# Rework of the kernel's closing output block: the last six scatter groups get separate PSUM banks, and one group's accumulation moves from the Vector engine to the Scalar and Pool engines

A Trainium2 kernel in raw Bass, reviewed for correctness before it was run.

## The reference

~~~python
import numpy as np
import jax
import jax.numpy as jnp
def _softmax(x, axis=-1):
    return jax.nn.softmax(x, axis=axis)
def _gelu(x):
    return jax.nn.gelu(x, approximate=True)
def _silu(x):
    return jax.nn.silu(x)
def _sigmoid(x):
    return jax.nn.sigmoid(x)
def _layernorm(x, axis=-1, eps=1e-05):
    m = jnp.mean(x, axis=axis, keepdims=True)
    v = jnp.var(x, axis=axis, keepdims=True)
    return (x - m) / jnp.sqrt(v + eps)
def _scatter_add(tgt, idx, src, axis=0):
    return tgt.at[idx].add(src)
def _segment_sum(src, seg, n):
    return jax.ops.segment_sum(src, seg, n)
kernel_name = 'mk_gps_d1_gnn_r8_0fdfbe'
def setup_inputs(seed: int=0):
    np.random.seed(seed)
    _w = jnp.asarray
    def _rec_inputs():
        import jax
        import jax.numpy as jnp
        _gk = jax.random.key(seed)
        x = -0.0005963 + 1.001 * jax.random.normal(jax.random.fold_in(_gk, 1), (384, 1024), jnp.float32)
        src = jax.random.randint(jax.random.fold_in(_gk, 2), (12288,), 0, 384, jnp.int32)
        dst = jax.random.randint(jax.random.fold_in(_gk, 3), (12288,), 0, 384, jnp.int32)
        _o = jnp.argsort(dst, stable=True)
        src = src[_o]
        dst = dst[_o]
        edge_type_5 = jax.random.randint(jax.random.fold_in(_gk, 12), (12288,), 0, 5, jnp.int32)
        return (x, src, dst, edge_type_5)
    x, src, dst, edge_type_5 = _rec_inputs()
    def _L0_gnn_setup():
        import jax, jax.numpy as jnp
        import numpy as np
        N = 384
        E = 12288
        IN_F = 1024
        OUT_F = 1024
        H = 16
        D = OUT_F // H
        NUM_ETYPES = 4
        def _build_mask(edge_index, edge_type, edge_type_weights, dtype):
            src, dst = (edge_index[0], edge_index[1])
            w = jax.nn.softplus(edge_type_weights)
            mask = jnp.full((N, N), -jnp.inf, dtype=dtype)
            mask = mask.at[src, dst].set(w[edge_type - 1])
            diag = jnp.diagonal(mask)
            idx = jnp.arange(N)
            mask = mask.at[idx, idx].set(jnp.where(jnp.isneginf(diag), w[3], diag))
            return mask
        key = jax.random.key(seed)
        ks = jax.random.split(key, 20)
        p = lambda k, shape: jax.random.normal(k, shape, dtype=jnp.float32) * 0.02
        return {'x': jax.random.normal(ks[0], (N, IN_F), dtype=jnp.float32), 'edge_index': jax.random.randint(ks[1], (2, E), 0, N), 'edge_type': jax.random.randint(ks[2], (E,), 1, NUM_ETYPES + 1), 'edge_type_weights': jnp.ones((NUM_ETYPES,), jnp.float32) + 0.1 * jax.random.normal(ks[3], (NUM_ETYPES,), dtype=jnp.float32), 'wq': p(ks[4], (OUT_F, IN_F)), 'bq': p(ks[5], (OUT_F,)), 'wk': p(ks[6], (OUT_F, IN_F)), 'bk': p(ks[7], (OUT_F,)), 'wv': p(ks[8], (OUT_F, IN_F)), 'bv': p(ks[9], (OUT_F,)), 'wiq': p(ks[10], (OUT_F, OUT_F)), 'biq': p(ks[11], (OUT_F,)), 'wik': p(ks[12], (OUT_F, OUT_F)), 'bik': p(ks[13], (OUT_F,)), 'wiv': p(ks[14], (OUT_F, OUT_F)), 'biv': p(ks[15], (OUT_F,)), 'wo': p(ks[16], (OUT_F, OUT_F)), 'bo': p(ks[17], (OUT_F,))}
    _L0_gnn_all = _L0_gnn_setup()
    _L0_gnn_in = {k: v for k, v in _L0_gnn_all.items() if k in ('edge_type_weights', 'wq', 'bq', 'wk', 'bk', 'wv', 'bv', 'wiq', 'biq', 'wik', 'bik', 'wiv', 'biv', 'wo', 'bo')}
    del _L0_gnn_all
    def _L0_mix_setup():
        import jax, jax.numpy as jnp
        import numpy as np
        NUM_HEADS = 16
        EPS = 1e-06
        def _split_heads(t, h):
            b, s, d = t.shape
            return t.reshape(b, s, h, d // h).transpose(0, 2, 1, 3)
        key = jax.random.key(seed)
        ks = jax.random.split(key, 6)
        b, s, d = (4, 512, 1024)
        scale = 1.0 / np.sqrt(d)
        return {'x': jax.random.normal(ks[0], (b, s, d), dtype=jnp.float32), 'wq': jax.random.normal(ks[1], (d, d), dtype=jnp.float32) * scale, 'wk': jax.random.normal(ks[2], (d, d), dtype=jnp.float32) * scale, 'wv': jax.random.normal(ks[3], (d, d), dtype=jnp.float32) * scale, 'wo': jax.random.normal(ks[4], (d, d), dtype=jnp.float32) * scale, 'bo': jnp.zeros((d,), dtype=jnp.float32)}
    _L0_mix_all = _L0_mix_setup()
    _L0_mix_in = {k: v for k, v in _L0_mix_all.items() if k in ('wq', 'wk', 'wv', 'wo', 'bo')}
    del _L0_mix_all
    def _L0_ffn_setup():
        import jax, jax.numpy as jnp
        import numpy as np
        DMODEL = 1024
        N_EXPERTS = 32
        EXPERT_SIZE = 512
        N_HEADS = 4
        WEIGHT_SCALE = 1.0
        key = jax.random.key(seed)
        k0, k1, k2, k3 = jax.random.split(key, 4)
        x = jax.random.normal(k0, (2, 256, DMODEL), dtype=jnp.float32)
        expert_sel = jax.random.normal(k1, (N_EXPERTS, DMODEL), dtype=jnp.float32) * DMODEL ** (-0.5)
        keys = jax.random.normal(k2, (N_EXPERTS, DMODEL, EXPERT_SIZE), dtype=jnp.float32) * DMODEL ** (-0.5)
        values = jax.random.normal(k3, (N_EXPERTS, EXPERT_SIZE, DMODEL), dtype=jnp.float32) * (N_EXPERTS * EXPERT_SIZE) ** (-0.5)
        return {'x': x, 'expert_sel': expert_sel, 'keys': keys, 'values': values}
    _L0_ffn_all = _L0_ffn_setup()
    _L0_ffn_in = {k: v for k, v in _L0_ffn_all.items() if k in ('expert_sel', 'keys', 'values')}
    del _L0_ffn_all
    return {'x': x, 'src': src, 'dst': dst, 'edge_type_5': edge_type_5, 'L0_gnn_edge_type_weights': _L0_gnn_in['edge_type_weights'], 'L0_gnn_wq': _L0_gnn_in['wq'], 'L0_gnn_bq': _L0_gnn_in['bq'], 'L0_gnn_wk': _L0_gnn_in['wk'], 'L0_gnn_bk': _L0_gnn_in['bk'], 'L0_gnn_wv': _L0_gnn_in['wv'], 'L0_gnn_bv': _L0_gnn_in['bv'], 'L0_gnn_wiq': _L0_gnn_in['wiq'], 'L0_gnn_biq': _L0_gnn_in['biq'], 'L0_gnn_wik': _L0_gnn_in['wik'], 'L0_gnn_bik': _L0_gnn_in['bik'], 'L0_gnn_wiv': _L0_gnn_in['wiv'], 'L0_gnn_biv': _L0_gnn_in['biv'], 'L0_gnn_wo': _L0_gnn_in['wo'], 'L0_gnn_bo': _L0_gnn_in['bo'], 'L0_mix_wq': _L0_mix_in['wq'], 'L0_mix_wk': _L0_mix_in['wk'], 'L0_mix_wv': _L0_mix_in['wv'], 'L0_mix_wo': _L0_mix_in['wo'], 'L0_mix_bo': _L0_mix_in['bo'], 'L0_ffn_expert_sel': _L0_ffn_in['expert_sel'], 'L0_ffn_keys': _L0_ffn_in['keys'], 'L0_ffn_values': _L0_ffn_in['values']}
def reference(x, src, dst, edge_type_5, L0_gnn_edge_type_weights, L0_gnn_wq, L0_gnn_bq, L0_gnn_wk, L0_gnn_bk, L0_gnn_wv, L0_gnn_bv, L0_gnn_wiq, L0_gnn_biq, L0_gnn_wik, L0_gnn_bik, L0_gnn_wiv, L0_gnn_biv, L0_gnn_wo, L0_gnn_bo, L0_mix_wq, L0_mix_wk, L0_mix_wv, L0_mix_wo, L0_mix_bo, L0_ffn_expert_sel, L0_ffn_keys, L0_ffn_values):
    import jax
    import jax.numpy as jnp
    def _L0_gnn_ref(x, edge_index, edge_type, edge_type_weights, wq, bq, wk, bk, wv, bv, wiq, biq, wik, bik, wiv, biv, wo, bo):
        import jax, jax.numpy as jnp
        import numpy as np
        N = 384
        E = 12288
        IN_F = 1024
        OUT_F = 1024
        H = 16
        D = OUT_F // H
        NUM_ETYPES = 4
        def _build_mask(edge_index, edge_type, edge_type_weights, dtype):
            src, dst = (edge_index[0], edge_index[1])
            w = jax.nn.softplus(edge_type_weights)
            mask = jnp.full((N, N), -jnp.inf, dtype=dtype)
            mask = mask.at[src, dst].set(w[edge_type - 1])
            diag = jnp.diagonal(mask)
            idx = jnp.arange(N)
            mask = mask.at[idx, idx].set(jnp.where(jnp.isneginf(diag), w[3], diag))
            return mask
        q = x @ wq.T + bq
        k = x @ wk.T + bk
        v = x @ wv.T + bv
        q2 = (q @ wiq.T + biq).reshape(N, H, D).transpose(1, 0, 2)
        k2 = (k @ wik.T + bik).reshape(N, H, D).transpose(1, 0, 2)
        v2 = (v @ wiv.T + biv).reshape(N, H, D).transpose(1, 0, 2)
        mask = _build_mask(edge_index, edge_type, edge_type_weights, x.dtype)
        scale = 1.0 / np.sqrt(D).astype(np.float32)
        scores = jnp.einsum('hnd,hmd->hnm', q2, k2) * scale + mask[None]
        attn = jax.nn.softmax(scores, axis=-1)
        out = jnp.einsum('hnm,hmd->hnd', attn, v2)
        out = out.transpose(1, 0, 2).reshape(N, OUT_F)
        return out @ wo.T + bo
    def _L0_mix_ref(x, wq, wk, wv, wo, bo):
        import jax, jax.numpy as jnp
        import numpy as np
        NUM_HEADS = 16
        EPS = 1e-06
        def _split_heads(t, h):
            b, s, d = t.shape
            return t.reshape(b, s, h, d // h).transpose(0, 2, 1, 3)
        h = NUM_HEADS
        q = _split_heads(x @ wq.T, h)
        k = _split_heads(x @ wk.T, h)
        v = _split_heads(x @ wv.T, h)
        qf = jax.nn.elu(q) + 1.0
        kf = jax.nn.elu(k) + 1.0
        k_sum = jnp.sum(kf, axis=-2)
        denom = jnp.sum(qf * k_sum[:, :, None, :], axis=-1, keepdims=True) + EPS
        kv = jnp.einsum('bhsd,bhse->bhde', kf, v)
        q_kv = jnp.einsum('bhsd,bhde->bhse', qf, kv)
        out = q_kv / denom
        b, _, s, dh = out.shape
        out = out.transpose(0, 2, 1, 3).reshape(b, s, h * dh)
        return out @ wo.T + bo
    def _L0_ffn_ref(x, expert_sel, keys, values):
        import jax, jax.numpy as jnp
        import numpy as np
        DMODEL = 1024
        N_EXPERTS = 32
        EXPERT_SIZE = 512
        N_HEADS = 4
        WEIGHT_SCALE = 1.0
        B, S, D = x.shape
        xt = x.reshape(-1, D)
        N = xt.shape[0]
        sel_logits = jnp.einsum('nd,ed->ne', xt, expert_sel)
        gates = jax.nn.sigmoid(sel_logits)
        sel_val, sel_idx = jax.lax.top_k(gates, N_HEADS)
        gate_full = jnp.zeros_like(gates).at[jnp.arange(N)[:, None], sel_idx].set(sel_val)
        scores = jax.nn.relu(jnp.einsum('nd,edf->nef', xt, keys))
        scores = scores * gate_full[:, :, None]
        out = jnp.einsum('nef,efv->nv', scores, values)
        return out.reshape(B, S, -1)
    edge_index = jnp.stack([src, dst])
    xn = _layernorm(x, axis=-1)
    x = x + _L0_gnn_ref(xn, edge_index, edge_type_5, L0_gnn_edge_type_weights, L0_gnn_wq, L0_gnn_bq, L0_gnn_wk, L0_gnn_bk, L0_gnn_wv, L0_gnn_bv, L0_gnn_wiq, L0_gnn_biq, L0_gnn_wik, L0_gnn_bik, L0_gnn_wiv, L0_gnn_biv, L0_gnn_wo, L0_gnn_bo) + _L0_mix_ref(xn[None], L0_mix_wq, L0_mix_wk, L0_mix_wv, L0_mix_wo, L0_mix_bo)[0]
    x = x + _L0_ffn_ref(_layernorm(x, axis=-1)[None], L0_ffn_expert_sel, L0_ffn_keys, L0_ffn_values)[0]
    return x
_drawn_inputs = setup_inputs
def setup_inputs(seed=0):
    import zlib
    import numpy as np
    out = dict(_drawn_inputs(seed))
    spreads = {'L0_mix_bo': (0.0, 0.1)}
    factors = {'L0_gnn_edge_type_weights': 3.941,
     'L0_gnn_wq': 2.854,
     'L0_gnn_bq': 8.0,
     'L0_gnn_wk': 2.888,
     'L0_gnn_bk': 64.0,
     'L0_gnn_wiq': 3.92,
     'L0_gnn_biq': 8.0,
     'L0_gnn_wik': 2.929,
     'L0_gnn_bik': 64.0,
     'L0_mix_wq': 3.88,
     'L0_mix_wk': 2.995,
     'L0_gnn_bv': 3.105}
    for name, (base, spread) in spreads.items():
        noise = np.random.default_rng([zlib.crc32(name.encode()), seed]).standard_normal(out[name].shape)
        drawn = base * np.exp(spread * noise) if base else spread * noise
        out[name] = jnp.asarray(drawn.astype(out[name].dtype))
    for name, factor in factors.items():
        out[name] = (out[name] * factor).astype(out[name].dtype)
    return out
~~~

## The kernel before

This version passed the check below.

Parts that the change does not touch are left out, as marked.

~~~python
from contextlib import ExitStack
import concourse.bass as bass
from concourse import mybir
F32 = mybir.dt.float32
FR = mybir.dt.float32r
F16 = mybir.dt.float16
BF = mybir.dt.bfloat16
I32 = mybir.dt.int32
U32 = mybir.dt.uint32
ACT = mybir.ActivationFunctionType
ALU = mybir.AluOpType
AX_X = mybir.AxisListType.X
P = 128
N = 384
NT = N // P
D = 1024
DC = D // P
H = 16
HD = D // H
E = 12288
EC = E // P
LAYERS = EC // 2
GROUPS = [0, 3, 1, 4, 2, 5]
GROUP = 16
FAR_EDGE = 1048576.0
NE = 32
ES = 512
EF = ES // P
TOPK = 4
HALF = 512
LANES = 64
SHARE = 32
WHOLE = NE // 2
FIXED = 8
LATE = NE - 4
SHARES_MAX = 44
TURNS_MAX = 1 + (SHARES_MAX + 3) // 4
SEATS = LATE + 4 * TURNS_MAX + 4
SLOTS = WHOLE + TURNS_MAX + 2
FAR = 4096.0
NOBODY = 2048.0
NEG = -1.0e30
EPS_LN = 1e-5
EPS_MIX = 1e-6
RAW = 4
SUB = 4
RING = 16
PTS = 4
PAIRS = H // 2
EARLY = 8
STEPS = PAIRS * NT
XRING = 19
BLOCK = 4
LEAD = 3
BIAS_PIECES = 4
TABLE_AT = 6
GATE_PARTS = 3
MAGIC = 0x5F3759DF - 0x40000000 - 0x400000
PROJ = [("mq", "F"), ("mk", "T"), ("mv", "T"), ("v", "F"), ("mo", "T"), ("q", "F"), ("v2", "T"),
        ("k", "F"), ("q2", "F"), ("k2", "F"), ("o", "T")]
CHUNKS = 4 * len(PROJ)
SUBS = 2 * CHUNKS
COLS = ["bq", "bk", "bv", "biq", "bik"]
CONSTS_AT = [("ident", P), ("after", P), ("ones", P), ("pair", P), ("iota", N), ("layer", EC), ("own", 2 * NT), ("first", NE)]
N_CONST = 4
N_ROWS = 3
# ... lines 67 to 92 left out
def gps_layer_kernel(nc, x, edges, etw, W, cols, rows, selT, keys, values, C, xt_dram, out):
# ... lines 94 to 96 left out
    with ctx:
        def sb(name, shape, dt):
            return ctx.enter_context(nc.sbuf_tensor(name, shape, dt))
        def sem(name):
            return ctx.enter_context(nc.semaphore(name))
# ... lines 102 to 105 left out
        KB = 1024
        A0, A1, A2, F0, F1, F2 = 0, 24 * KB, 48 * KB, 72 * KB, 84 * KB, 96 * KB
        MASK = 108 * KB + 128
        BIV = MASK + NT * N * 4
        RAW_AT = BIV + 4 * KB
        WH_AT, WL_AT = RAW_AT + 32 * KB, RAW_AT + 48 * KB
# ... lines 112 to 199 left out
        plane = [nc.dram_tensor(f"plane{k}", (N * N, 1), F32).ap() for k in range(2)]
        key_dram = nc.dram_tensor("key_dram", (E, 1), F32).ap()
# ... lines 202 to 222 left out
        banks = ctx.enter_context(nc.psum_tensor("ps", [P, 8, 512], F32))
# ... lines 224 to 295 left out
        s_first = sem("s_first")
        s_in = sem("s_in")
        s_1s = sem("s_1s")
        s_ra = sem("s_ra")
        s_slots = sem("s_slots")
        s_seat = sem("s_seat")
        s_seats = sem("s_seats")
        s_tab = sem("s_tab")
        s_g = [sem("s_g0"), sem("s_g1")]
        s_xT = sem("s_xT")
        s_xa = sem("s_xa")
        s_xd = sem("s_xd")
        s_h = sem("s_h")
        s_hT = sem("s_hT")
        s_he = sem("s_he")
        s_yh = sem("s_yh")
        s_yl = sem("s_yl")
        s_place = sem("s_place")
        s_put = sem("s_put")
        s_add = sem("s_add")
        s_out = sem("s_out")
        s_rv_a = sem("s_rv_a")
        att_units = H * NT
        def nth_split(s):
            return s + 1
        def normed_by(u):
            hp, k = u // 6, u % 6
            return "DVE" if k == 5 else "ACT" if k == 2 and hp % 2 == 0 else "POOL"
        def nth_normed(u):
            return sum(normed_by(v) == normed_by(u) for v in range(u + 1))
        def score_bank(u):
            return u % 4 if u < EARLY else (1, 0, 2, 4, 5, 3)[u % 6]
        def turn_bank(u):
            return ((0, 2, 4, 7, 5, 6) if u < 6 else (1, 0, 4, 5, 6, 3) if u < 6 * (PAIRS - 1) else (6, 3, 4, 5, 6, 3))[u % 6]
        elu_banks = []
        def head_rows(side):
            return slice(HD * side, HD * side + HD)
        def exps(act, u):
            act.wait_ge(s_m, u + 1)
            nc.scalar.activation(sm[:, u % RING, :], sm[:, u % RING, :], ACT.Exp, scale=-1.0, bias=mx[:, 1, u:u + 1],
                                 accum_out=mx[:, 2, u:u + 1]).then_inc(s_e, 1)
        def normed_act(act, u):
            act.wait_ge(s_rv_a, u // 2 + 1)
            nc.scalar.activation(sm[:, u % RING, :], sm[:, u % RING, :], ACT.Copy, scale=mx[:, 3, u:u + 1]).then_inc(s_pa, 1)
        def attention_act(act, split_out):
            def turned_even(hp, k):
# ... lines 342 to 345 left out
                nc.scalar.activation(pT[:, 2 * (hp % 2), :, k // 2 * P:(k // 2 + 1) * P],
                                     ps[turn_bank(u)][:, 0:N].rearrange("p (c n) -> p c n", n=P), ACT.Copy).then_inc(s_pt, 1)
            def pair_hi(hp):
                act.wait_ge(s_pv, hp + 1)
                nc.scalar.activation(mbh[:, hp, :], ps[7][:, 0:N], ACT.Copy).then_inc(s_oh_hi, 1)
            for u in (EARLY - 2, EARLY - 1):
                exps(act, u)
# ... lines 353 to 431 left out
        def attention_pool(pool):
            for i in range(STEPS):
                pool.wait_ge(s_rv_a, i + 1)
                for u in (2 * i, 2 * i + 1):
                    if normed_by(u) != "POOL":
                        continue
                    nc.gpsimd.tensor_scalar(sm[:, u % RING, :], sm[:, u % RING, :], mx[:, 3, u:u + 1], None, ALU.mult).then_inc(s_p, 1)
        def scores(pe, i):
            hp, n, u = i // NT, i % NT, 2 * i
# ... lines 441 to 518 left out
            values_of(PAIRS - 1)
            out_part(6, DC)
        block = ctx.enter_context(nc.Block())
        def bank_filled(eng, j, b):
            if b == j["banks"] - 1 and j["sub_end"] > j["sub"]:
                eng.wait_ge(s_used, j["sub_end"])
            else:
                eng.wait_ge(s_bank, j["signals"] + b + 1)
        def split_early(name):
            k = order.index(name)
            return k + 1 == len(order) or jobs[order[k + 1]]["kind"] is not None
        def load_done(c):
            return 16 * (c // RAW + 1)
        def ring_landed(c, j):
            return 16 * (loads_before[c] + 1) + 16 * j
        def spent(c):
            return before[c] // 2 + 1
        def keys_at(s):
            return 8 * s - 4 if s >= 2 else 8 * s
        def values_at(s):
            return 8 * s + 8 if s == 1 or 2 <= s < WHOLE - 1 else 4 if s == 0 else 8 * WHOLE - 4
        put_banks, end_banks = (6, 7, 4, 5, 6, 7), (6, 7, 0, 1, 6, 7)
        share_keys, share_values = [8 * WHOLE - 20 + n for n in (0, 1, 8, 9)], [8 * WHOLE - 8 + n for n in (0, 1, 4, 5)]
        turn_banks, part_banks, logit_banks = [(3, 7), (0, 1), (2, 3)], (4, 7, 4), (5, 7, 7)
        o1_done = jobs["o1"]["first"] + 1
        @block.sync
        def _(sp):
            for t in range(NT):
                sp.dma_start(acc[:, t, :], x[t * P:(t + 1) * P, :]).then_inc(s_x[t], 16)
            sp.dma_start(ei[:, :, :], edges).then_inc(s_edges, 16)
            sp.wait_ge(s_x[NT - 2], 16)
            for c in range(CHUNKS):
                if c >= RAW:
                    sp.wait_ge(s_lo, 2 * (c - RAW + 1))
                n = PROJ[c // 4][0]
                sp.dma_start(raw[:, c % RAW, :, :], W[n][c % 4]).then_inc(s_load[c % RAW], 16)
                if c == RAW + 1:
                    for to, n in ((bo_b, "bo"), (mbo_b, "mbo"), (biv_b, "biv")):
                        sp.dma_start(to[:, :], rows[n].to_broadcast([P, D])).then_inc(s_rows, 16)
            def expert_chunks(src_ap, first_seat, c):
                e = [sp.value_load(slotx[0:1, q:q + 1], min_val=0, max_val=NE - 1) for q in (first_seat, first_seat + 1)]
                for half in range(2):
                    for side in range(2):
# ... lines 562 to 597 left out
            for q in range(2, WHOLE - 2):
                expert_chunks(values, 2 * q, values_at(q))
                if q + 2 < WHOLE - 1:
                    expert_chunks(keys, 2 * q + 4, keys_at(q + 2))
            turns = sp.value_load(slots[0:1, 0:1], min_val=1, max_val=TURNS_MAX)
            with sp.Fori(0, turns) as i:
                later = (i + 15) >> 4
                e = [sp.value_load(slotx[0:1, bass.ds(4 * i + LATE + q, 1)], min_val=0, max_val=NE - 1) for q in range(6)]
                for src_ap, half0, places, sides in ((keys, 0, share_keys, (2, 3)), (values, 2, share_values, (0, 1)), (values, 2, share_values, (2, 3))):
                    for half in range(2):
                        for q in sides:
                            n = places[q] + 2 * half
                            at_first = spent(n)
                            in_turn = 4 * WHOLE - 4 + half0 + half + 1
                            sp.wait_ge(s_spent, at_first + 4 * i + later * (in_turn - at_first))
                            sp.dma_start(ring[at_place[n]], src_ap[bass.ds(e[q], 1), half].rearrange("a p k n -> p (a k) n"))\
                                .then_inc(s_ring[at_place[n]], 16)
                for half in range(2):
                    for q in range(2):
                        n = share_keys[q] + 2 * half
                        sp.wait_ge(s_spent, 4 * WHOLE + half + 1 + 4 * i)
                        sp.dma_start(ring[at_place[n]], keys[bass.ds(e[4 + q], 1), half].rearrange("a p k n -> p (a k) n"))\
                            .then_inc(s_ring[at_place[n]], 16)
            for half in range(2):
                for q in range(2):
                    n = share_keys[q] + 2 * half
                    sp.wait_ge(s_ring[at_place[n]], ring_landed(n, turns))
            for v in range(2):
                for t in range(NT):
                    sp.wait_ge(s_add, 6 * (WHOLE - 1) + 6 * turns + 3 * v + t + 1)
                    cs = slice(v * HALF, (v + 1) * HALF)
                    sp.dma_start(out[t * P:(t + 1) * P, cs], acc[:, t, cs]).then_inc(s_out, 16)
            sp.wait_ge(s_out, 16 * 2 * NT)
        @block.gpsimd
        def _(pool):
            nc.gpsimd.memset(none[:, :], NEG).then_inc(s_none, 1)
            nc.gpsimd.memset(power[:, :], -0.5).then_inc(s_none, 1)
            pool.wait_ge(s_ef, 1)
            nc.gpsimd.tensor_scalar(ef[:, 3, :], ef[:, 0, :], float(N), None, ALU.mult).then_inc(s_far, 1)
            pool.wait_ge(s_far, 1)
            nc.gpsimd.tensor_tensor(ef[:, 3, :], ef[:, 3, :], ef[:, 1, :], ALU.add).then_inc(s_key, 1)
            def rows_of_keys(k):
                g = GROUP * GROUPS[k]
                pool.dma_start(key_rows[k % 3][:, :], key_dram[g * P:(g + GROUP) * P, :].rearrange("e o -> o e").to_broadcast([P, GROUP * P]))\
                    .then_inc(s_rowk[k % 3], 16)
            pool.wait_ge(s_none, 2)
            pool.wait_ge(s_var, 1)
            nc.gpsimd.tensor_tensor(mv2[:, :, 2], mv2[:, :, 1], power[:, :], ALU.pow).then_inc(s_root, 1)
            pool.wait_ge(s_keyc, 1)
            pool.dma_start(key_dram.rearrange("(g p) o -> g (p o)", p=P), key_t[0:EC, :]).then_inc(s_keyd, 16)
            pool.wait_ge(s_keyd, 16)
            for k in range(3):
                rows_of_keys(k)
# ... lines 651 to 657 left out
            pool.wait_ge(s_xn_a, 1)
            pieces = [slice(k * D // BIAS_PIECES, (k + 1) * D // BIAS_PIECES) for k in range(BIAS_PIECES)]
            for cs in pieces:
                nc.gpsimd.tensor_tensor(mbo_b[:, cs], mbo_b[:, cs], bo_b[:, cs], ALU.add).then_inc(s_bias, 1)
            pool.wait_ge(s_bias, BIAS_PIECES)
            for t in range(NT):
                for cs in pieces:
                    nc.gpsimd.tensor_tensor(acc[:, t, cs], acc[:, t, cs], mbo_b[:, cs], ALU.add).then_inc(s_bias, 1)
            pool.wait_ge(s_init, 16 * 2 * NT)
            pool.wait_ge(s_weight, 1)
            for t in range(NT):
                nc.gpsimd.indirect_dma_start(plane[0], bass.IndirectOffsetOnAxis(diag[:, t:t + 1].bitcast(U32), 0), w4[:, 4, 3:4], None,
                                             bounds_check=N * N - 1, oob_is_err=False).then_inc(s_init, 16)
            pool.wait_ge(s_init, 16 * 3 * NT)
            pool.wait_ge(s_idx, 2)
            rows_of_keys(4)
            for k in range(0, len(GROUPS), 2):
                pool.wait_ge(s_idx, k + 2)
                for q in range(GROUP):
# ... lines 677 to 679 left out
                    for m in range(2):
                        g = GROUP * GROUPS[k + m] + q
                        c = GROUP * (k // 2) + q
                        if c >= 1:
                            pool.wait_ge(s_edge[m], 16 * c)
                        nc.gpsimd.indirect_dma_start(plane[m], bass.IndirectOffsetOnAxis(idx[:, g:g + 1].bitcast(U32), 0), code[:, g:g + 1], None,
                                                     bounds_check=N * N - 1, oob_is_err=False).then_inc(s_edge[m], 16)
            pool.wait_ge(s_free, jobs["mix2"]["first"] + jobs["mix2"]["banks"])
# ... lines 688 to 694 left out
            def gather(s, p, count):
                nc.gpsimd.tensor_copy(gcol[p][:, :], gidx[:, bass.ds(s, 1)]).then_inc(s_pch, 1)
                pool_wait(s_pch, count)
                nc.gpsimd.indirect_dma_start(xg, None, xt_dram, bass.IndirectOffsetOnAxis(gcol[p][:, :].bitcast(U32), 0),
                                             bounds_check=N - 1, oob_is_err=False).then_inc(s_g[p], 16)
            def row_out(t):
# ... lines 701 to 704 left out
            pool.wait_ge(s_used, SUBS)
            nc.gpsimd.memset(small[:, 2, :], 0.0).then_inc(s_zero, 1)
            nc.gpsimd.tensor_scalar(small[:, 0, :], cst["iota"][:, 0:NE], FIXED - 0.5, None, ALU.is_ge).then_inc(s_movable, 1)
            nc.gpsimd.memset(xg, 0.0).then_inc(s_pch, 1)
            row_out(2)
            pool.wait_ge(s_pch, 1)
            for t in range(NT):
                pool.wait_ge(s_xtd[t], 16)
            pool.wait_ge(s_tab, 1)
            nc.gpsimd.indirect_dma_start(xg, None, xt_dram, bass.IndirectOffsetOnAxis(gidx[:, 1:2].bitcast(U32), 0),
                                         bounds_check=N - 1, oob_is_err=False).then_inc(s_g[1], 16)
            with pool.Fori(0, WHOLE // 2 - 1) as j:
                for p in range(2):
                    pool_wait(s_xT, 2 * j + p + 1)
                    gather(2 * j + p + 2, p, 2 * j + p + 2)
            pool_wait(s_xT, WHOLE - 1)
            gather(WHOLE, 0, WHOLE)
            pool.wait_ge(s_slots, 1)
            turns = pool.value_load(slots[0:1, 0:1], min_val=1, max_val=TURNS_MAX)
            with pool.Fori(0, turns) as i:
                pool_wait(s_xT, i + WHOLE)
                gather(i + WHOLE + 1, 1, i + WHOLE + 1)
            pool_wait(s_g[0], 16 * (WHOLE // 2))
            pool_wait(s_g[1], 16 * (WHOLE // 2) + 16 * turns)
        @block.scalar
        def _(act):
            act.dma_start(call[:, 0:P], C["all"][:, 0:P]).then_inc(s_ident, 16)
            act.wait_ge(s_edges, 16)
            nc.scalar.activation(ef[:, 0:3, :], ei[:, :, :], ACT.Copy).then_inc(s_ef, 1)
            act.wait_ge(s_x[NT - 1], 16)
            act.dma_start(w4[:, 0, :], etw.to_broadcast([P, 4])).then_inc(s_const, 16)
            act.dma_start(call[:, P:], C["all"][:, P:]).then_inc(s_const, 16)
            act.dma_start(col[:, :, :], cols).then_inc(s_const, 16)
            act.dma_start(sel[:, :, :], selT).then_inc(s_const, 16)
            done = [0]
            chain = [0]
            def link(ins):
                chain[0] += 1
                ins.then_inc(s_ach, 1)
                act.wait_ge(s_ach, chain[0])
            def split(upto):
                for s in range(done[0], min(upto, SUBS)):
                    c = s // 2
                    act.wait_ge(s_load[c % RAW], load_done(c))
                    if s >= SUB:
                        act.wait_ge(s_used, s - SUB + 1)
                    nc.scalar.activation(wh[:, s % SUB], raw[:, c % RAW, 2 * (s % 2):2 * (s % 2) + 2, :], ACT.Copy)\
                        .then_inc(s_hi, 1)
                done[0] = max(done[0], min(upto, SUBS))
# ... lines 754 to 759 left out
            act.wait_ge(s_keyt, 1)
            nc.scalar.activation(key_t[0:EC, :], ps[0][0:EC, 0:P], ACT.Copy).then_inc(s_keyc, 1)
            act.wait_ge(s_shift, 1)
            nc.scalar.activation(xn[:, NT - 1, 0:HALF], acc[:, NT - 1, 0:HALF], ACT.Identity, scale=mv2[:, NT - 1, 2:3],
                                 bias=mv2[:, NT - 1, 3:4]).then_inc(s_xn_a, 1)
            split(1)
            for name in order:
# ... lines 767 to 781 left out
                if name == "o1":
                    for to, what in ((after_h, after), (ones_h, ones), (iota_h, cst["iota"][:, 0:P])):
                        nc.scalar.activation(to, what, ACT.Copy).then_inc(s_half, 1)
                    nc.scalar.activation(rank_of_lane.rearrange("p (h a b) -> p h a b", h=P // SHARE, b=BLOCK),
                                         cst["iota"][:, 0:P].rearrange("p (h b a) -> p h a b", h=P // SHARE, b=BLOCK), ACT.Copy).then_inc(s_half, 1)
                oh_ = int(name[-1]) if name[-1].isdigit() else 0
                for b in range(j["banks"]):
# ... lines 789 to 796 left out
                    if base in ("xT", "mT"):
                        bank_filled(act, j, b)
                        if name == "mT0" and b == 0:
                            act.wait_ge(s_bias, BIAS_PIECES * (NT + 1))
                            act.wait_ge(s_init, 16 * 3 * NT)
                        nc.scalar.activation((xnh if base == "xT" else mbh)[:, 4 * oh_ + b, :], pb[:, 0:N], ACT.Copy).then_inc(s_ahi, 1)
                    elif base in into:
                        bank_filled(act, j, b)
# ... lines 805 to 818 left out
            def turned_rows(t, half):
                act.wait_ge(s_xtt, 2 * t + half + 1)
                nc.scalar.activation(xtT[:, 4 * half:4 * half + 4, t * P:(t + 1) * P],
                                     ps[turn_banks[t][half]][:, :].rearrange("p (c t) -> p c t", t=P), ACT.Copy).then_inc(s_xtc, 1)
            def parts_out(t):
                act.wait_ge(s_part, t + 1)
                nc.scalar.activation(parts[t][:, :], ps[part_banks[t]][:, 0:P], ACT.Copy).then_inc(s_parted, 1)
            def gate_exp(t):
                act.wait_ge(s_r, t + 1)
# ... lines 828 to 840 left out
            for half in range(2):
                act.wait_ge(s_first, half + 1)
                nc.scalar.activation(xgT[0][:, 4 * half:4 * half + 4, :], x_halves[half], ACT.Copy).then_inc(s_xa, 1)
            act.wait_ge(s_token, 1)
            act.wait_ge(s_in, 1)
            for t in range(NT):
                nc.scalar.activation(slot1h_h[:, t, :, :], inslot_h[:, t, :, :], ACT.Copy, scale=token[:, t:t + 1]).then_inc(s_1s, 1)
            def x_evict(s, p):
                act.wait_ge(s_xT, s)
                nc.scalar.activation(xgT[p][:, 0:4, :], x_halves[0], ACT.Copy).then_inc(s_xa, 1)
            def h_evict(s, gate=None, shared=False):
                if shared:
                    act.wait_ge(s_spent, 4 * s + 2)
                else:
                    act.wait_ge(s_spent, (2, 6)[s] if isinstance(s, int) and s < 2 else 4 * s)
                nc.scalar.activation(hsb[:, :], ps[0][:, :], ACT.Relu, scale=tabf[:, bass.ds(s, 1)] if gate is None else gate).then_inc(s_h, 1)
            def hT_evict(s, p):
                act.wait_ge(s_hT, s + 1)
                nc.scalar.activation(hT[p][:, :, :], ps[1][:, :].rearrange("p (c t) -> p c t", t=P), ACT.Copy).then_inc(s_he, 1)
            def y_hi(s, v, first=False, after_last=0):
                act.wait_ge(s_spent, 3 + v if first else 4 * s + 5 + v - after_last)
                if not first:
                    act.wait_ge(s_put, 6 * s - 3 + 3 * v)
                    nc.scalar.activation(yh[:, v, :], ps[4 + v], ACT.Copy).then_inc(s_yh, 1)
                else:
                    act.wait_ge(s_gate, 2)
                    nc.scalar.activation(yh[:, v, :], ps[4 + v], ACT.Copy, scale=tabf[:, 0:1]).then_inc(s_yh, 1)
            def act_slot(s, p, first=False, x_ahead=True):
                h_evict(s + 1)
# ... lines 870 to 881 left out
            y_hi(0, 1, first=True)
            x_evict(1, 1)
            act.wait_ge(s_gate, 2)
            h_evict(1)
            x_evict(2, 0)
            hT_evict(1, 1)
            act_slot(1, 1, first=True)
            with act.Fori(1, WHOLE // 2 - 1) as j:
                for p in range(2):
                    act_slot(2 * j + p, p)
            act_slot(WHOLE - 2, 0)
            for v in range(2):
                y_hi(WHOLE - 1, v, after_last=2)
            act.wait_ge(s_slots, 1)
            turns = act.value_load(slots[0:1, 0:1], min_val=1, max_val=TURNS_MAX)
            with act.Fori(0, turns) as i:
                h_evict(i + WHOLE, shared=True)
                hT_evict(i + WHOLE, 0)
                x_evict(i + WHOLE + 1, 0)
                for v in range(2):
                    y_hi(i + WHOLE, v, after_last=2)
        @block.vector
        def _(dve):
            chain = [0]
            def link(ins):
                chain[0] += 1
                ins.then_inc(s_dch, 1)
                dve.wait_ge(s_dch, chain[0])
            done = [0]
            units = [0]
            def same_keys(u):
                k, c = u // 4, u % 4
                if c == 0:
                    dve.wait_ge(s_rowk[k % 3], 16 * (k // 3 + 1))
                for q in range(4 * c, 4 * c + 4):
                    g = GROUP * GROUPS[k] + q
                    link(nc.vector.scalar_tensor_tensor(junk[:, :], key_rows[k % 3][:, q * P:(q + 1) * P], ef[:, 3, g:g + 1],
                                                        after[:, :], ALU.is_equal, ALU.mult, accum_out=dup[:, g:g + 1]))
                if c == 3:
                    gs = slice(GROUP * GROUPS[k], GROUP * GROUPS[k] + GROUP)
                    nc.vector.scalar_tensor_tensor(idx[:, gs], dup[:, gs], FAR_EDGE, ef[:, 3, gs], ALU.mult, ALU.add).then_inc(s_idx, 1)
            def split(upto):
                for s in range(done[0], min(upto, SUBS)):
# ... lines 925 to 932 left out
            def row_stats(t, k):
                link(nc.vector.bn_stats(stats[:, t, k, :], acc[:, t, k * 512:(k + 1) * 512]))
            def norms(t0, t1, out_tile, done_sem, parts):
                for t in range(t0, t1):
# ... lines 937 to 966 left out
            for t, half in ((0, 0), (0, 1), (1, 0), (1, 1), (NT - 1, 1)):
                cs = slice(half * HALF, (half + 1) * HALF)
                nc.vector.tensor_scalar(xn[:, t, cs], acc[:, t, cs], mv2[:, t, 0:1], mv2[:, t, 2:3], ALU.subtract, ALU.mult).then_inc(s_xn, 1)
            def first_lo(kb, done_sem):
                dve.wait_ge(s_hi, nth_split(0))
# ... lines 972 to 979 left out
            for name in order:
# ... lines 981 to 1014 left out
                for b in range(j["banks"]):
# ... lines 1016 to 1049 left out
                    elif base == "v2":
                        if half == 0 and b == 0:
                            dve.wait_ge(s_rows, 16 * N_ROWS)
                        cs = slice(half * HALF, (half + 1) * HALF)
                        nc.vector.tensor_tensor(v2[:, b, cs], pb[:, :], biv_b[:, cs], ALU.add).then_inc(s_free, 1)
                    elif base in ("mo", "o"):
                        cs = slice(half * HALF, (half + 1) * HALF)
                        nc.vector.tensor_tensor(acc[:, b, cs], pb[:, :], acc[:, b, cs], ALU.add).then_inc(s_free, 1)
                        if name == "o1":
                            dve.wait_ge(s_free, j["first"] + b + 1)
# ... lines 1060 to 1225 left out
            def x_evict(s, p):
                dve.wait_ge(s_xT, s)
                nc.vector.tensor_copy(xgT[p][:, 4:8, :], x_halves[1]).then_inc(s_xd, 1)
            def place_of(s, p):
                nc.vector.tensor_scalar(place[p][:, :], iota[:, :], tokf[:, bass.ds(s, 1)], None, ALU.is_equal).then_inc(s_place, 1)
# ... lines 1231 to 1237 left out
            def y_add(s, g, bank):
                dve.wait_ge(s_put, 6 * s + g + 1)
                rows_of = acc[:, g % NT, g // NT * HALF:(g // NT + 1) * HALF]
                nc.vector.tensor_tensor(rows_of, ps[bank], rows_of, ALU.add).then_inc(s_add, 1)
            def dve_slot(s, p, x_ahead=True, adds=True):
                if adds:
                    for g in range(6):
                        y_add(s - 1, g, put_banks[g])
                if x_ahead:
                    x_evict(s + 2, p)
# ... lines 1248 to 1253 left out
            place_of(0, 0)
            y_lo(0, 0)
            y_lo(0, 1)
            x_evict(1, 1)
            for g in range(6):
                y_add(0, g, put_banks[g])
            x_evict(2, 0)
            dve_slot(1, 1, adds=False)
            with dve.Fori(1, WHOLE // 2 - 1) as j:
                for p in range(2):
                    dve_slot(2 * j + p, p)
            dve_slot(WHOLE - 2, 0)
            dve_slot(WHOLE - 1, 0, x_ahead=False)
            turns = dve.value_load(slots[0:1, 0:1], min_val=1, max_val=TURNS_MAX)
            with dve.Fori(0, turns) as i:
                for g in range(6):
                    y_add(i + WHOLE - 1, g, put_banks[g])
                x_evict(i + WHOLE + 1, 0)
                place_of(i + WHOLE, 0)
                for v in range(2):
                    y_lo(i + WHOLE, v)
            for g in range(6):
                y_add(turns + WHOLE - 1, g, end_banks[g])
        @block.tensor
        def _(pe):
            def mm3(o, ah, al, bh_, bl_, start, stop):
                nc.tensor.matmul(o, ah, bh_, start=start, stop=False)
                nc.tensor.matmul(o, ah, bl_, start=False, stop=False)
                return nc.tensor.matmul(o, al, bh_, start=False, stop=stop)
            def keep_turning(count):
                for _ in range(count):
                    nc.tensor.transpose(ps[7][:, 0:P], ident, ident)
            def keep_warm(count):
                for _ in range(count):
                    nc.tensor.matmul(ps[0][:, :], ones_h, after_h[:, None, :].to_broadcast([P, 4, P]), start=True, stop=True)
            src_of = {"mq": (xnh, xnl), "mk": (xnh, xnl), "mv": (xnh, xnl), "v": (xnh, xnl), "q": (xnh, xnl), "k": (xnh, xnl),
                      "mo": (mbh, mbl), "v2": (mah, mal), "q2": (mbh, mbl), "k2": (mah, mal), "o": (mbh, mbl)}
            needs = {"mo": "mT", "v2": "v", "q2": "q", "k2": "k", "mq": "xT"}
            end = {n: jobs[n]["first"] + jobs[n]["banks"] for n in order}
            pe.wait_ge(s_ident, 16)
            def out_part(i0, i1):
                j = jobs["o0"]
                for i in range(i0, i1):
# ... lines 1297 to 1304 left out
                    for b in range(NT):
                        bs = slice(b * P, (b + 1) * P)
                        last = mm3(ps[4 * j["set"] + b][:, :], mbh[:, i, bs], mbl[:, i, bs], wh[:, s % SUB, i % 2, :], wl[:, s % SUB, i % 2, :],
                                   i == 0, i == DC - 1)
# ... lines 1309 to 1531 left out
            def two_experts(c, to, what, k, kc, first, fin):
                for side in range(2):
                    half = slice(LANES * side, LANES * side + LANES)
                    if kc == 0:
                        pe.wait_ge(s_ring[at_place[c + side]], ring_landed(c + side, 0))
# ... lines 1537 to 1539 left out
            def shared(places, to, what, half, i, first, fin):
                for k in range(4):
                    for q in range(4):
                        n = places[q] + 2 * half
                        lanes = slice(SHARE * q, SHARE * q + SHARE)
                        if k == 0:
                            pe.wait_ge(s_ring[at_place[n]], ring_landed(n, i))
# ... lines 1547 to 1549 left out
            def shared_slot(i):
                s = i + WHOLE
                pe.wait_ge(s_xa, s + 2)
                pe.wait_ge(s_h, s)
                shared(share_keys, ps[0], xgT[0][:, 0:4], 0, i, True, False)
                pe.wait_ge(s_xd, s)
                shared(share_keys, ps[0], xgT[0][:, 4:8], 1, i, False, True)
                put_block(s - 1, 0)
                h_T(s)
                x_T(s + 1, 1, 16 * i + 16 * (WHOLE // 2) + 16)
                pe.wait_ge(s_he, s + 1)
                for v in range(2):
                    pe.wait_ge(s_add, 6 * s - 3 + v)
                    shared(share_values, ps[4 + v], hT[0], v, i, True, True)
            def put(s, g, p, bank):
                v, t = g // NT, g % NT
                if g == 0:
                    pe.wait_ge(s_place, s + 1)
                if t == 0:
                    pe.wait_ge(s_yl, 2 * s + v + 1)
                to = place[p][:, t * P:(t + 1) * P]
                nc.tensor.matmul(ps[bank], to, yh[:, v, :], start=True, stop=False)
                nc.tensor.matmul(ps[bank], to, yl[:, v, :], start=False, stop=True).then_inc(s_put, 1)
            def put_block(s, p, where=put_banks, groups=range(6)):
                for g in groups:
                    if g in (0, 1) and (not isinstance(s, int) or s >= 1):
                        pe.wait_ge(s_add, 6 * s - 1 + g)
                    if g >= 4:
                        pe.wait_ge(s_add, 6 * s - 3 + g)
                    put(s, g, p, where[g])
            def do_keys(s, p):
                if isinstance(s, int) and s == 0:
                    pe.wait_ge(s_xa, 1)
                else:
                    pe.wait_ge(s_xa, s + 2)
                    pe.wait_ge(s_h, s)
                for k in range(DC):
                    if k == DC // 2:
                        if isinstance(s, int) and s == 0:
                            pe.wait_ge(s_xa, 2)
                        else:
                            pe.wait_ge(s_xd, s)
                    if k == TABLE_AT and isinstance(s, int) and s == 0:
                        token_table()
                    two_experts(keys_at(s) + 2 * (k // 4), ps[0], xgT[p], k, k % 4, k == 0, k == DC - 1)
            def do_values(s, p, v):
                if v == 0:
                    pe.wait_ge(s_he, s + 1)
                if v == 1 and isinstance(s, int) and s == 0:
                    pe.wait_ge(s_tab, 2)
                if not isinstance(s, int) or s >= 1:
                    pe.wait_ge(s_add, 6 * s - 3 + v)
                for k in range(EF):
                    two_experts(values_at(s) + 2 * v, ps[4 + v], hT[p], k, k, k == 0, k == EF - 1)
            def x_T(s, p, landed):
                pe.wait_ge(s_g[p], landed)
                pe.wait_ge(s_xa, s + 1)
                if not isinstance(s, int) or s >= 2:
                    pe.wait_ge(s_xd, s - 1)
                for b in range(DC):
                    last = nc.tensor.transpose(ps[2 + b // 4][:, (b % 4) * P:(b % 4 + 1) * P], xg[:, b * P:(b + 1) * P], ident[:, :])
                last.then_inc(s_xT, 1)
            def h_T(s):
# ... lines 1613 to 1615 left out
                for b in range(EF):
                    last = nc.tensor.transpose(ps[1][:, b * P:(b + 1) * P], hsb[:, b * P:(b + 1) * P], ident[:, :])
                last.then_inc(s_hT, 1)
            def pe_slot(s, p):
# ... lines 1620 to 1652 left out
def kernel(**inputs):
# ... lines 1654 to 1659 left out
    def given(name, a):
        a = _np.ascontiguousarray(a)
        arrays["in_" + name] = a
        return nc.dram_tensor("in_" + name, a.shape, _mybir.dt.from_np(a.dtype), kind="ExternalInput").ap()
# ... lines 1664 to 1671 left out
    W = {n: given("w_" + n, weight_layout(a[names[n]])) for n, _ in PROJ}
# ... lines 1673 to 1680 left out
    consts = {
        "ident": _np.eye(P), "after": p[None, :] > p[:, None], "ones": _np.ones((P, P)),
        "pair": (p[None, :] // HD) == (p[:, None] // HD), "iota": _np.tile(_np.arange(N), (P, 1)),
        "layer": _np.tile(4 * (_np.arange(EC) % LAYERS) + 32, (P, 1)), "own": _np.concatenate([tok, FAR - tok], axis=1),
        "first": _np.tile(P * _np.arange(NE), (P, 1)),
    }
    C = {"all": given("c_all", _np.concatenate([_np.asarray(consts[n]).astype(f4) for n, _ in CONSTS_AT], axis=1))}
    C["iotah"] = given("c_iotah", consts["iota"].astype(_np.float16))
    xt_dram = nc.dram_tensor("xt_dram", (N, D), F32).ap()
    out = nc.dram_tensor("out_dram", (N, D), F32, kind="ExternalOutput").ap()
# ... lines 1691 to 1696 left out
~~~

## The change

The last expert slot leaves six put groups that must be added into `acc` and stored, and with `end_banks` reusing banks 6 and 7 the tensor engine had to wait for the first adds before it could finish. The change gives every closing group its own bank, taking banks 2 and 3 once the last transposed tokens have been evicted from them. Group 0 leaves the Vector engine: the Scalar engine copies bank 6 into the now idle `hsb`, and Pool adds `hsb` into `acc[:, 0, 0:HALF]`. The Vector engine adds groups 1 to 5 meanwhile, and the store loop sends each piece in the order in which it should become ready.

~~~diff
--- before.py
+++ after.py
@@ -313,8 +313,10 @@
         s_place = sem("s_place")
         s_put = sem("s_put")
         s_add = sem("s_add")
         s_out = sem("s_out")
+        s_aside = sem("s_aside")
+        s_add_pool = sem("s_add_pool")
         s_rv_a = sem("s_rv_a")
         att_units = H * NT
         def nth_split(s):
             return s + 1
@@ -536,9 +538,9 @@
         def keys_at(s):
             return 8 * s - 4 if s >= 2 else 8 * s
         def values_at(s):
             return 8 * s + 8 if s == 1 or 2 <= s < WHOLE - 1 else 4 if s == 0 else 8 * WHOLE - 4
-        put_banks, end_banks = (6, 7, 4, 5, 6, 7), (6, 7, 0, 1, 6, 7)
+        put_banks, end_banks = (6, 7, 4, 5, 6, 7), (6, 7, 0, 1, 2, 3)
         share_keys, share_values = [8 * WHOLE - 20 + n for n in (0, 1, 8, 9)], [8 * WHOLE - 8 + n for n in (0, 1, 4, 5)]
         turn_banks, part_banks, logit_banks = [(3, 7), (0, 1), (2, 3)], (4, 7, 4), (5, 7, 7)
         o1_done = jobs["o1"]["first"] + 1
         @block.sync
@@ -621,13 +623,15 @@
             for half in range(2):
                 for q in range(2):
                     n = share_keys[q] + 2 * half
                     sp.wait_ge(s_ring[at_place[n]], ring_landed(n, turns))
-            for v in range(2):
-                for t in range(NT):
-                    sp.wait_ge(s_add, 6 * (WHOLE - 1) + 6 * turns + 3 * v + t + 1)
-                    cs = slice(v * HALF, (v + 1) * HALF)
-                    sp.dma_start(out[t * P:(t + 1) * P, cs], acc[:, t, cs]).then_inc(s_out, 16)
+            for g in (1, 2, 0, 3, 4, 5):
+                if g == 0:
+                    sp.wait_ge(s_add_pool, 1)
+                else:
+                    sp.wait_ge(s_add, 6 * (WHOLE - 1) + 6 * turns + g)
+                t, cs = g % NT, slice(g // NT * HALF, (g // NT + 1) * HALF)
+                sp.dma_start(out[t * P:(t + 1) * P, cs], acc[:, t, cs]).then_inc(s_out, 16)
             sp.wait_ge(s_out, 16 * 2 * NT)
         @block.gpsimd
         def _(pool):
             nc.gpsimd.memset(none[:, :], NEG).then_inc(s_none, 1)
@@ -723,8 +727,10 @@
             turns = pool.value_load(slots[0:1, 0:1], min_val=1, max_val=TURNS_MAX)
             with pool.Fori(0, turns) as i:
                 pool_wait(s_xT, i + WHOLE)
                 gather(i + WHOLE + 1, 1, i + WHOLE + 1)
+            pool.wait_ge(s_aside, 1)
+            nc.gpsimd.tensor_tensor(acc[:, 0, 0:HALF], acc[:, 0, 0:HALF], hsb[:, :], ALU.add).then_inc(s_add_pool, 1)
             pool_wait(s_g[0], 16 * (WHOLE // 2))
             pool_wait(s_g[1], 16 * (WHOLE // 2) + 16 * turns)
         @block.scalar
         def _(act):
@@ -899,8 +905,10 @@
                 hT_evict(i + WHOLE, 0)
                 x_evict(i + WHOLE + 1, 0)
                 for v in range(2):
                     y_hi(i + WHOLE, v, after_last=2)
+            act.wait_ge(s_put, 6 * turns + 6 * (WHOLE - 1) + 1)
+            nc.scalar.activation(hsb[:, :], ps[end_banks[0]], ACT.Copy).then_inc(s_aside, 1)
         @block.vector
         def _(dve):
             chain = [0]
             def link(ins):
@@ -1271,9 +1279,9 @@
                 x_evict(i + WHOLE + 1, 0)
                 place_of(i + WHOLE, 0)
                 for v in range(2):
                     y_lo(i + WHOLE, v)
-            for g in range(6):
+            for g in range(1, 6):
                 y_add(turns + WHOLE - 1, g, end_banks[g])
         @block.tensor
         def _(pe):
             def mm3(o, ah, al, bh_, bl_, start, stop):
@@ -1573,9 +1581,12 @@
             def put_block(s, p, where=put_banks, groups=range(6)):
                 for g in groups:
                     if g in (0, 1) and (not isinstance(s, int) or s >= 1):
                         pe.wait_ge(s_add, 6 * s - 1 + g)
-                    if g >= 4:
+                    if g == 4 and where is end_banks:
+                        pe.wait_ge(s_xa, s + 3)
+                        pe.wait_ge(s_xd, s + 1)
+                    elif g >= 4 and where is put_banks:
                         pe.wait_ge(s_add, 6 * s - 3 + g)
                     put(s, g, p, where[g])
             def do_keys(s, p):
                 if isinstance(s, int) and s == 0:
~~~

## The check

The check is the build for the chip, then a run in the instruction-level simulator with its race detector on. The run must end, and the outputs must be finite and agree with the reference within bounds. The ways it can end:

A. it passes
B. a data race: two accesses to the same memory (SBUF, PSUM or DRAM) that nothing orders, a PSUM bank conflict among them
C. a semaphore race: a wait that different increments can meet, or an increment or clear that is not ordered with a wait and can change what the wait sees
D. deadlock or hang: instructions wait on each other for ever, whether the build finds the cycle, the simulator stops, or the run times out
E. NaN or inf turns up in an output or on the way
F. wrong values: finite, but they differ from the reference by more than the check allows
G. a read of memory that was never written or still holds another tile's data, or an access out of bounds
H. the build refuses the kernel: no space, an operand or instruction that the hardware rules do not allow, or a check of the builder such as low-precision accumulation
I. the chip stops the program with an error

## The review, before the run

Let s = `turns + WHOLE - 1`, the slot of the closing block, and base = 6·s.

**Banks 2 and 3 (new for groups 4 and 5).** Their last writer is `x_T(s + 1, ...)` in the last trip of `shared_slot`. Scalar empties the first half with `x_evict(i + WHOLE + 1, 0)` and Vector empties the second.
- `s_xa` gets 2 from the first slot and one per `x_evict`, so `x_evict(n)` leaves it at n + 2. `pe.wait_ge(s_xa, s + 3)` therefore means that x of slot s + 1 is out.
- `s_xd` is n after Vector's `x_evict(n)`, so `pe.wait_ge(s_xd, s + 1)` is the same point.
- The totals reached are WHOLE + turns + 2 and WHOLE + turns, exactly the waited values, so neither wait starves.
- Both waits stand at g == 4. Group 5 comes later on the same queue and needs none.
- Both evictions precede the last `y_hi` and `y_lo`, which group 0 already needs, so no cycle arises.

**Banks 6, 7, 0 and 1.** Groups 0 and 1 still wait `6 * s - 1 + g`, which covers the previous block's groups 4 and 5 in banks 6 and 7. Groups 2 and 3 keep banks 0 and 1 and their old ordering. Dropping the old g >= 4 wait is right, since bank 6 and bank 7 are now written once each. In the closing block Scalar alone reads bank 6 while Vector reads bank 7, so no two engines read the same bank there.

**`where is end_banks`.** Both tuples are single objects in the enclosing scope, and the default argument is `put_banks` itself. The shown Vector code uses only these two maps. The call lies in an omitted part, which the change leaves alone.

**`s_put` on Scalar.** Put (s, 0) makes it base + 1, and the wait is `6 * turns + 6 * (WHOLE - 1) + 1`, the same number. PE is the only producer.

**`hsb`.**
- Its last reader is `h_T(s)` in the last trip. Scalar waited for that in `hT_evict` (`s_hT >= s + 1`) before reaching the new copy.
- No `h_evict` follows the turns loop.
- Pool reads it behind `pool.wait_ge(s_aside, 1)`.
- It is 512 wide: it receives all of `ps[0]` and is cut into four 128-wide transposes. Those use the same `ident` as `xg` and land in fp32 PSUM, so fp32 is the consistent reading.

**`acc[:, 0, 0:HALF]`.** Vector last writes it at add base − 5. PE waits for base − 1 before put (s, 0), Scalar waits for that put, and Pool waits for Scalar. The chain orders Vector before Pool. The other closing adds touch disjoint columns or tiles.

**`s_add` against the stores.** Before the closing block, the Vector adds total 6·(WHOLE − 1) + 6·turns = base. Groups 1 to 5 then give base + 1 to base + 5, and SP waits base + g for those groups. Group 0 waits on `s_add_pool`. Six stores still meet `16 * 2 * NT` = 96.

**Progress.** Pool issues the last gather, slot turns + WHOLE, inside its loop before it blocks on `s_aside`. PE's last `x_T` therefore gets its data. Nothing that Scalar or PE needs comes after Pool's new wait.

**Legality.** Pool touches only SBUF, as the Trainium skill's PSUM page requires; Scalar does the PSUM read. The Pool add has the same form as the earlier bias add into `acc`. Runtime wait values on Scalar and PE already occur in `y_hi` and `put_block`. Two more semaphores are few against the 256 on the core, of which some are reserved.

**Numerics.** The same two fp32 operands are added once, on another engine.

**Least trust.** The declaration of `hsb` and its placement are omitted. A narrower dtype would cost precision in one sixth of the output. An alias with a live buffer is unlikely, because `hsb` already coexists with `acc`, `xg`, `ring`, `yh` and `yl` throughout the turns.

Chances: A 92%, B 2.5%, C 0.5%, D 1.5%, E 0.5%, F 1%, G 0.5%, H 1%, I 0.5%.

Forecast: A.

## The result

The version passed the check. It also gave the right result on a Trainium2 chip.

## Which parts matter

Each of these was run through the same check:

- the change without its part at lines 625 to 629 (from `for v in range(2):`) of the kernel before: failed with a data race ("RaceCondition: Single-core race (core 0) / READ(acc) without proper synchronization with prior op WRITE(acc) which is Pool instruction #216, but this READ is only synchronized with Pool instructions through #214. The current op is SDMA packets on HWDGE queue of SP (qSPDynamicHW) engines 0,1,2,3,4,5,6,7,8,9,10,11,12,13,14,15 (#183 on engine 0). / Prior Instruction I-2135 :  PL TensorTensor wait:S[s_aside]>=1 out=[dt.float32@acc_set:[[3072, 128], [1, 512]]] in=[dt.float32@acc_set:[[3072, 128], [1, 512]], dt.float32@hsb_101_set:[[512, 128], [1, 512]]] op=Al")
- the change without its part at lines 727 to 727 (from `pool_wait(s_g[0], 16 * (WHOLE // 2))`) of the kernel before: deadlocked ("DeadlockException: Deadlock detected! / simulate(): machine quiescent with 5 timeline(s) still parked — deadlock: /   core 0 I-1509: parked on SemWait { wait: SyncWait { sync_type: semaphore, id: 221, ant_name: Some("s_add_pool"), wait_mode: sem_ge_imm, wait_value: Some(1), wait_reg: None }, receive_overhead_ns: 0 }")

## Why

The change splits one ordered producer into two. Before it, Vector made all six closing adds and `s_add` alone described `acc`. After it, Vector makes five and Pool makes one, so every consumer of `acc` needs the right semaphore.

**The stores.** Let base be `6 * (WHOLE - 1) + 6 * turns`. Vector's closing loop is now `range(1, 6)`, so group g ends at base + g and the total is base + 5. The store loop waits for base + g, and for group 0 it uses `sp.wait_ge(s_add_pool, 1)`.

The run that kept the old store loop decides this place. Its first store, of `acc[:, 0, 0:HALF]`, waits for base + 1. That is now group 1's add, which says nothing about Pool. The detector reported a "READ(acc)" against Pool's TensorTensor on `acc`, synchronised "only" through Pool #214 while the writer is #216. By count, the old last wait of base + 6 could not be met either, but the race came first.

**The Pool add.** In SP's code order the wait on `s_add_pool` stands third, after the stores of groups 1 and 2. Its only increment is Pool's `tensor_tensor`, after the gather loop and behind `pool.wait_ge(s_aside, 1)`. With the Pool part left out, nobody raises the semaphore. The run stopped with an instruction parked on `s_add_pool`, wait value 1. The full version raises it with Pool's add. Its wait on `s_aside` closes no cycle either: Pool has issued its last gather before it blocks, so PE's last `x_T` still gets its data.

**`hsb`.** The last trip's `h_T` reads it, and Scalar's `hT_evict` has already waited `s_hT >= s + 1` before the closing copy. Pool's read waits for `s_aside`. The race message also prints `hsb` as `dt.float32` with 512 elements per row, so the detour through it does not narrow the dtype.

**`acc` between Vector and Pool.** Vector's last add to group 0's piece is base − 5. Put 0 waits for `6 * s - 1`, which is base − 1. Scalar waits for `s_put` at base + 1, and Pool waits for Scalar.

Keeping `range(6)` in Vector would have added bank 6 twice and shifted every `s_add` value by one (not run).

**Banks.** All six closing groups have different banks. Bank 6 is read by Scalar and bank 7 by Vector. Banks 2 and 3 last held the transposed tokens of slot s + 1. `pe.wait_ge(s_xa, s + 3)` and `pe.wait_ge(s_xd, s + 1)` equal the counts after both evictions of that slot, so they are met and cover both banks.

A wait one too high would never be met, since those counts are the totals (not run).

**What stays open.** No run leaves out the two new PE waits. Put 0 already needs `s_yl`, and Vector issues that slot's `y_lo` after its `x_evict`. `y_hi` likewise follows Scalar's `x_evict`. The waits may therefore only state an order that already exists. Nor was the Scalar copy or the new bank map left out alone. No timing is shown, so the evidence does not say whether the change is faster.

## On a chip

The Trainium skill's PSUM page says that two engines in one bank and quadrant at once raise an error and can corrupt data. The check counts a PSUM bank conflict among the data races, and this version passed it. The code gives each closing group its own bank, and the stated Trainium2 run gave the right result. How often it was run, and how long it took, is not shown.

## The review in hindsight

The forecast was right. The step that decided it was counting `s_add` anew after Vector lost a group: base + 1 to base + 5 for groups 1 to 5, with group 0 on its own semaphore. The run with the old store loop failed exactly where that count no longer matches.

The progress argument, that Pool "issues the last gather" before it blocks, concerns `s_aside`. The deadlocked run printed an instruction parked on `s_add_pool`, a wait that the review names only in its paragraph on the stores.

One of the two doubts named as least trusted, the dtype of `hsb`, had been answered only by an inference from the transposes. The race message later printed it as float32 with 512 elements per row.

One small gap: the review treated the two new PE waits as what protects banks 2 and 3. It noted that both evictions precede the `y_hi` and `y_lo` that group 0 already needs, but used this only to rule out a cycle and did not ask whether it makes the waits redundant.

## What to carry to other kernels

When one step of a counted series moves to another engine, recount every wait on the old semaphore. A threshold left as it was can still be met, but by a different increment, and the reader can then race with the new producer, as the run with the old store loop shows. Check also that the new semaphore has an increment on the path actually taken, because the run without the Pool add parked on it for ever. When scratch or PSUM banks take on a second use at a kernel's end, name the last reader of the first use and the wait that covers it.
